# Start-up rework: edge-key preparation, the window check, the bias products and first-load queues spread over VectorE, ScalarE, GpSimd and SP

A Trainium2 kernel in raw Bass, reviewed for correctness before it was run.

## The reference

~~~python
import numpy as np
import jax
import jax.numpy as jnp
def _softmax(x, axis=-1):
    return jax.nn.softmax(x, axis=axis)
def _gelu(x):
    return jax.nn.gelu(x, approximate=True)
def _silu(x):
    return jax.nn.silu(x)
def _sigmoid(x):
    return jax.nn.sigmoid(x)
def _layernorm(x, axis=-1, eps=1e-05):
    m = jnp.mean(x, axis=axis, keepdims=True)
    v = jnp.var(x, axis=axis, keepdims=True)
    return (x - m) / jnp.sqrt(v + eps)
def _scatter_add(tgt, idx, src, axis=0):
    return tgt.at[idx].add(src)
def _segment_sum(src, seg, n):
    return jax.ops.segment_sum(src, seg, n)
kernel_name = 'mk_gnn_preln_d2_gnn_r8_67fe4c'
def setup_inputs(seed: int=0):
    np.random.seed(seed)
    _w = jnp.asarray
    def _rec_inputs():
        import jax
        import jax.numpy as jnp
        _gk = jax.random.key(seed)
        x = -0.0002928 + 1 * jax.random.normal(jax.random.fold_in(_gk, 1), (1024, 512), jnp.float32)
        _s = jax.random.randint(jax.random.fold_in(_gk, 2), (16384,), 0, 1024, jnp.int32)
        _d = jax.random.randint(jax.random.fold_in(_gk, 3), (16384,), 0, 1024, jnp.int32)
        _loop = jnp.arange(1024, dtype=jnp.int32)
        src = jnp.concatenate([_s, _d, _loop])
        dst = jnp.concatenate([_d, _s, _loop])
        _o = jnp.argsort(dst, stable=True)
        src = src[_o]
        dst = dst[_o]
        return (x, src, dst)
    x, src, dst = _rec_inputs()
    def _L0_gnn_setup():
        import jax, jax.numpy as jnp
        import numpy as np
        NEG = -1000000.0
        key = jax.random.key(seed)
        ks = jax.random.split(key, 8)
        N, D_IN, D_Q, D_K, E = (1024, 512, 512, 512, 32768)
        s = 1.0 / np.sqrt(D_IN)
        return {'x': jax.random.normal(ks[0], (N, D_IN), dtype=jnp.float32), 'edge_index': jax.random.randint(ks[1], (2, E), 0, N, dtype=jnp.int64), 'Wq': jax.random.normal(ks[2], (D_IN, D_Q), dtype=jnp.float32) * s, 'bq': jax.random.normal(ks[3], (D_Q,), dtype=jnp.float32) * 0.01, 'Wk': jax.random.normal(ks[4], (D_IN, D_K), dtype=jnp.float32) * s, 'bk': jax.random.normal(ks[5], (D_K,), dtype=jnp.float32) * 0.01, 'Wv': jax.random.normal(ks[6], (D_IN, D_K), dtype=jnp.float32) * s, 'bv': jax.random.normal(ks[7], (D_K,), dtype=jnp.float32) * 0.01}
    _L0_gnn_all = _L0_gnn_setup()
    _L0_gnn_in = {k: v for k, v in _L0_gnn_all.items() if k in ('Wq', 'bq', 'Wk', 'bk', 'Wv', 'bv')}
    del _L0_gnn_all
    def _L1_gnn_setup():
        import jax, jax.numpy as jnp
        import numpy as np
        N = 6250
        DIM = 512
        E = 18750
        key = jax.random.key(seed)
        k_x, k_src, k_dst, k_w, k_b = jax.random.split(key, 5)
        x = jax.random.normal(k_x, (N, DIM), dtype=jnp.float32)
        src = jax.random.randint(k_src, (E,), 0, N)
        dst = jax.random.randint(k_dst, (E,), 0, N)
        edge_index = jnp.stack([src, dst], axis=0)
        bound = 1.0 / np.sqrt(DIM)
        W = jax.random.uniform(k_w, (DIM, DIM), minval=-bound, maxval=bound, dtype=jnp.float32)
        b = jax.random.uniform(k_b, (DIM,), minval=-bound, maxval=bound, dtype=jnp.float32)
        alpha = jnp.float32(0.5)
        return {'x': x, 'edge_index': edge_index, 'num_nodes': N, 'alpha': alpha, 'W': W, 'b': b}
    _L1_gnn_all = _L1_gnn_setup()
    _L1_gnn_in = {k: v for k, v in _L1_gnn_all.items() if k in ('alpha', 'W', 'b')}
    del _L1_gnn_all
    return {'x': x, 'src': src, 'dst': dst, 'L0_gnn_Wq': _L0_gnn_in['Wq'], 'L0_gnn_bq': _L0_gnn_in['bq'], 'L0_gnn_Wk': _L0_gnn_in['Wk'], 'L0_gnn_bk': _L0_gnn_in['bk'], 'L0_gnn_Wv': _L0_gnn_in['Wv'], 'L0_gnn_bv': _L0_gnn_in['bv'], 'L1_gnn_alpha': _L1_gnn_in['alpha'], 'L1_gnn_W': _L1_gnn_in['W'], 'L1_gnn_b': _L1_gnn_in['b']}
def reference(x, src, dst, L0_gnn_Wq, L0_gnn_bq, L0_gnn_Wk, L0_gnn_bk, L0_gnn_Wv, L0_gnn_bv, L1_gnn_alpha, L1_gnn_W, L1_gnn_b):
    import jax
    import jax.numpy as jnp
    def _L0_gnn_ref(x, edge_index, Wq, bq, Wk, bk, Wv, bv):
        import jax, jax.numpy as jnp
        import numpy as np
        NEG = -1000000.0
        q = x @ Wq + bq
        k = x @ Wk + bk
        v = x @ Wv + bv
        N = x.shape[0]
        adj = jnp.zeros((N, N), dtype=x.dtype).at[edge_index[0], edge_index[1]].set(1.0)
        a = q @ k.T / jnp.sqrt(jnp.asarray(q.shape[-1], dtype=x.dtype))
        a = a * adj + (1.0 - adj) * NEG
        attn = jax.nn.softmax(a, axis=-1)
        return attn @ v
    def _L1_gnn_ref(x, edge_index, num_nodes, alpha, W, b):
        import jax, jax.numpy as jnp
        import numpy as np
        N = 6250
        DIM = 512
        E = 18750
        src = edge_index[0]
        dst = edge_index[1]
        agg = jax.ops.segment_sum(x[src], dst, num_segments=num_nodes)
        deg = jax.ops.segment_sum(jnp.ones_like(dst, dtype=x.dtype), dst, num_segments=num_nodes)
        deg = jnp.maximum(deg, 1.0)
        agg = agg / deg[:, None]
        return x + alpha * (agg @ W.T + b)
    edge_index = jnp.stack([src, dst])
    h = jnp.maximum(_layernorm(x, axis=-1), 0.0)
    x = x + _L0_gnn_ref(h, edge_index, L0_gnn_Wq, L0_gnn_bq, L0_gnn_Wk, L0_gnn_bk, L0_gnn_Wv, L0_gnn_bv)
    h = jnp.maximum(_layernorm(x, axis=-1), 0.0)
    x = x + _L1_gnn_ref(h, edge_index, 1024, L1_gnn_alpha, L1_gnn_W, L1_gnn_b)
    return x
_drawn_inputs = setup_inputs
def setup_inputs(seed=0):
    import zlib
    import numpy as np
    out = dict(_drawn_inputs(seed))
    spreads = {}
    factors = {'L0_gnn_bq': 64.0, 'L0_gnn_bk': 64.0, 'L0_gnn_bv': 6.21, 'L1_gnn_b': 7.539}
    for name, (base, spread) in spreads.items():
        noise = np.random.default_rng([zlib.crc32(name.encode()), seed]).standard_normal(out[name].shape)
        drawn = base * np.exp(spread * noise) if base else spread * noise
        out[name] = jnp.asarray(drawn.astype(out[name].dtype))
    for name, factor in factors.items():
        out[name] = (out[name] * factor).astype(out[name].dtype)
    return out
~~~

## The kernel before

This version passed the check below.

Parts that the change does not touch are left out, as marked.

~~~python
import concourse.bass as bass
from concourse import mybir
from contextlib import ExitStack
from itertools import groupby
import math
F32 = mybir.dt.float32
F32R = mybir.dt.float32r
BF16 = mybir.dt.bfloat16
I32 = mybir.dt.int32
I8 = mybir.dt.int8
ALU = mybir.AluOpType
ACT = mybir.ActivationFunctionType
AX = mybir.AxisListType
P = 128
N, D, E = 1024, 512, 33792
NT = N // P
KD = D // P
ET = E // P
HALF = N // 2
NEG = -1.0e6
EPS = 1e-5
SCALE = 1.0 / float(D) ** 0.5
GRP = 64
NG = N // GRP
TPB = 33
EXACT = 4096
BATCH = 8
NB = ET // BATCH
RING = 3
STEP = 4
SLACK, DRIFT = 2.0, 6.0
# ... lines 32 to 34 left out
WIN = max(width(t) for t in range(ET))
LAG = [i for i in range(1, TPB) if P * i // TPB - P * (i - 1) // TPB < STEP]
# ... lines 37 to 43 left out
FIRST = {g: min(t for t in range(ET) if any(p[0] == g for p in pieces(t))) for g in range(NG)}
LAST = {g: max(t for t in range(ET) if any(p[0] == g for p in pieces(t))) for g in range(NG)}
PE_ORDER = ("Mk0 Mk1 c1 bb c2 M0 c2 T0 c1 M1 T1 c1 T2 c1 M2 c1 M3 c1 T3 c2 G0 T4 G1 G2 g c2 T5 c1 G3 T6 T7 u c3 G4 G5 G6 c3 "
           "V0 c3 V1 V2 V3 c2 G7 V4 c2 V5 c2 V6 V7 c3")
ACT_ORDER = ("sum0 sum1 sq0 sum2 sum3 k0 sq1 sq2 rows0 k1 sum4 T0 rows1 sq3 rows2 sum5 T1 T2 k2 sum6 sq4 M0 M1 rows3 M2 M3 "
           "k3 T3 k4 wv0 rows4 sq5 sum7 sq6 T4 rows5 sq7 k5 G0 T5 rows6 k6 G1 rows7 T6 T7 G2 G3 u G4 k7 wv1 k8 G5 G6 k9 V0 "
           "k10 V1 V2 k11 V3 G7 k12 k13 V4 V5 V6 k14 V7 k15")
DVE_ORDER = ("o4 bb o4 T0 o3 T1 T2 M0 o1 M1 M2 M3 T3 gsum o1 usum o2 T4 g wv0 o2 G0 T5 o1 T6 G1 T7 G2 o2 dot0 dot1 G3 dot2 "
           "wv1 u o2 G4 o2 dot3 G5 dot4 G6 V0 o1 V1 o3 dot5 o1 V2 dot6 V3 G7 o2 V4 dot7 o2 V5 V6 V7")
WARM = 8
# ... lines 54 to 65 left out
PE_STEPS, ACT_STEPS, DVE_STEPS = steps(PE_ORDER), steps(ACT_ORDER), steps(DVE_ORDER)
PROJ = [s for s in PE_STEPS if s[0] in ("M", "u", "G", "V")]
NPROJ = len(PROJ)
def gnn_kernel(nc, x_d, src_d, dst_d, wqT_d, wkT_d, wv_d, wT_d, bq_d, bk_d, bv_d, b_d, alpha_d, out_d):
    with ExitStack() as ctx:
        ctx.enter_context(nc.sbuf_tensor("arena", [P, 53150], F32))
# ... lines 72 to 79 left out
        def place(name, shape, dt, offset):
            return nc.alloc_sbuf_tensor_at(name, shape, dt, offset=offset)
        def small(name, shape, dt):
            size = 2 if dt == BF16 else 4
            for s in shape[1:]:
                size *= s
            return place(name, shape, dt, region(size))
        KB = 1024
# ... lines 88 to 91 left out
        GT = [place("GT_hi", [P, NT, KD, P], F32R, r_G), place("GT_lo", [P, NT, KD, P], F32R, r_G + 16 * KB)]
# ... lines 93 to 98 left out
        V = [place("V_hi", [P, NT, D], F32R, r_V), place("V_lo", [P, NT, D], F32R, r_V + 16 * KB)]
        h1 = place("h1", [P, NT, D], F32, r_V)
        o_sb = place("o_sb", [P, NT, D], F32, r_V)
        A = place("A", [P, NT, N], F32R, r_A)
        A_f = A[:, :, :].bitcast(F32)
        A_i = A[:, :, :].bitcast(I32)
        R = place("R", [P, NT, N], I8, r_R)
        u_sb = place("u_sb", [P, D], F32, r_R)
        uh = [place(f"uh{i}", [P, D], F32, r_R + (2 + 4 * i) * KB) for i in range(2)]
        xs = place("xs", [P, NT, D], F32, r_x)
        wv = [place("wv_hi", [P, KD, D], F32R, r_W0), place("wv_lo", [P, KD, D], F32R, r_W0 + 8 * KB)]
        wv_raw = place("wv_raw", [P, KD, D], F32, r_W0 + 8 * KB)
        KEY = 1280
        iota_i = place("iota_i", [P, NT * WIN], I32, r_W2)
        win_i = place("win_i", [P, ET], I32, r_W2 + KEY)
        win0 = place("win0", [P, ET], F32, r_W2 + 2 * KEY)
        key_t = [place(f"key_t{i}", [P, ET], F32, r_W2 + (3 + i) * KEY) for i in range(4)]
        wide = place("wide", [P, ET], F32, r_W2 + 9 * KEY)
        win_f = place("win_f", [P, ET // TPB, TPB], F32, r_W2 + 10 * KEY)
        top_f = place("top_f", [P, ET], F32, r_W2 + 11 * KEY)
        key_i = [place(f"key_i{i}", [P, ET], I32, r_W2 + (7 + i) * KEY) for i in range(2)]
        M = [place("M_hi", [P, KD, D], F32R, r_W2), place("M_lo", [P, KD, D], F32R, r_W2 + 8 * KB)]
        pr = [place(f"pr{i}", [P, N], F32, r_W0 + 4 * KB * i) for i in range(2)]
        pT = [[place(f"pT_hi{i}", [P, NT, P], F32R, r_W0 + (8 + 8 * i) * KB),
               place(f"pT_lo{i}", [P, NT, P], F32R, r_W0 + (12 + 8 * i) * KB)] for i in range(2)]
        h2f = [place(f"h2f{i}", [P, D], F32, r_W0 + (24 + 2 * i) * KB) for i in range(2)]
        r_st = [place(f"r_st{i}", [P, HALF], F32R, r_W0 + (24 + 2 * i) * KB) for i in range(2)]
        b_sb = place("b_sb", [P, D], F32, r_W0 + 28 * KB)
        bv_sb = place("bv_sb", [P, D], F32, r_W0 + 30 * KB)
        ohL = place("ohL", [P, RING, BATCH, P], BF16, r_W1)
# ... lines 129 to 140 left out
        wt_raw = place("wt_raw", [P, KD, D], F32, r_W1 + 8 * KB)
        r_e = region(4 * ET * 4)
        src_i, dst_i = (place(n, [P, ET], I32, r_e + 4 * ET * i) for i, n in enumerate(("src_i", "dst_i")))
        lo_b, key_b = (place(n, [P, ET, 2], BF16, r_e + 4 * ET * (2 + i)) for i, n in enumerate(("lo_b", "key_b")))
        dsum = place("dsum", [P, N], F32R, r_e)
        iotaW = small("iotaW", [P, NT * WIN], BF16)
        ident, ones_r = small("ident", [P, P], F32), small("ones_r", [P, P], F32R)
        bqk = small("bqk", [P, 2, KD], F32)
        bqk_s = small("bqk_s", [P, 2, KD], F32)
        bprod, g0 = small("bprod", [P, KD + 1], F32), small("g0", [P, KD], F32)
        bb, c_f, negc = small("bb", [P, 1], F32), small("c_f", [P, NT], F32), small("negc", [P, NT], F32)
        bn = small("bn", [P, NT, 6], F32)
        mv = small("mv", [P, NT, 2], F32)
        xsum, xsq, nmean = (small(n, [P, NT], F32) for n in ("xsum", "xsq", "nmean"))
        nhalf = small("nhalf", [P, 1], F32)
        diag_d = small("diag_d", [P, P], BF16)
        var_e, rstd, nmr = (small(n, [P, 2, NT], F32) for n in ("var_e", "rstd", "nmr"))
        negmax, rowsum, rinv = (small(n, [P, NT], F32) for n in ("negmax", "rowsum", "rinv"))
        deg, deg_g, rdeg = (small(n, [P, NT], F32) for n in ("deg", "deg_g", "rdeg"))
# ... lines 160 to 162 left out
        bank = [ctx.enter_context(nc.psum_tensor(f"bank{i}", [P, 512], F32)) for i in range(8)]
        def sem(name):
            return ctx.enter_context(nc.semaphore(name))
# ... lines 166 to 169 left out
        consts = sem("consts")
        tables = sem("tables")
        pool_chain, dve_chain = sem("pool_chain"), sem("dve_chain")
        oh_ready, oh_used = sem("oh_ready"), sem("oh_used")
        count_kept = sem("count_kept")
        w_hi = sem("w_hi")
        w_lo = sem("w_lo")
        wv_lo = sem("wv_lo")
        vec_ready = sem("vec_ready")
        dots = sem("dots")
        g_sum, u_sum = sem("g_sum"), sem("u_sum")
        g_ps, g_kept = sem("g_ps"), sem("g_kept")
        summed, centred, squared, stats = sem("summed"), sem("centred"), sem("squared"), sem("stats")
        normed, relu = sem("normed"), sem("relu")
        hT_ps, hT_hi, hT_lo = sem("hT_ps"), sem("hT_hi"), sem("hT_lo")
        proj, proj_hi, proj_lo = sem("proj"), sem("proj_hi"), sem("proj_lo")
        res_ready = sem("res_ready")
        bb_ps, bb_kept, c_ready = sem("bb_ps"), sem("bb_kept"), sem("c_ready")
        deg_sums, deg_ps, deg_kept, flag_ready = (sem(n) for n in ("deg_sums", "deg_ps", "deg_kept", "flag_ready"))
# ... lines 189 to 197 left out
        def f(ap):
            return ap.bitcast(F32)
        def bcast(ap, dim, n):
            return ap.unsqueeze(dim).broadcast_to([*ap.shape[:dim], n, *ap.shape[dim:]])
        def score_bank(i, q):
# ... lines 203 to 206 left out
        @block.sync
        def _(sp):
            def rows_in(i):
                sp.dma_start(xs[:, 2 * i:2 * i + 2, :],
                             x_d[2 * i * P:(2 * i + 2) * P, :].rearrange("(t p) n -> p t n", p=P)).then_inc(ld_x[i], 16)
            for k in range(KD):
                if k == 2:
                    rows_in(0)
                    rows_in(1)
                for raw, w_d, loaded in ((wq_raw, wqT_d, ld_wq), (wk_raw, wkT_d, ld_wk)):
                    sp.dma_start(raw[:, k, :], w_d[k * P:(k + 1) * P, :]).then_inc(loaded[k], 16)
            rows_in(2)
            rows_in(3)
            sp.dma_start(wv_raw[:, :, :], wv_d.rearrange("(k p) n -> p k n", p=P)).then_inc(ld_wv, 16)
            sp.wait_ge(proj, proj_index(("G", NT - 1)) + 1)
            sp.dma_start(bv_sb[:, :], bv_d.partition_broadcast(P)).then_inc(ld_bv, 16)
            sp.wait_ge(proj, NPROJ)
            sp.dma_start(b_sb[:, :], b_d.partition_broadcast(P)).then_inc(ld_b, 16)
            sp.wait_ge(counts_final, 1)
            sp.wait_ge(res_ready, NT)
            sp.dma_start(wt_raw[:, :, :], wT_d.rearrange("(k p) n -> p k n", p=P)).then_inc(ld_wt, 16)
            for n, (j, cols) in enumerate(OUT):
                sp.wait_ge(out_ready, n + 1)
                sp.dma_start(out_d[j * P:(j + 1) * P, cols], o_sb[:, j, cols]).then_inc(stored, 16)
            sp.wait_ge(stored, 16 * len(OUT))
        @block.gpsimd
        def _(pool):
            chain = [0]
            def link(ins):
                chain[0] += 1
                ins.then_inc(pool_chain, 1)
                pool.wait_ge(pool_chain, chain[0])
            nc.gpsimd.memset(f(ones_r[:, :]), 1.0).then_inc(consts, 1)
            nc.gpsimd.iota(iota_i[:, 0:NT * WIN], [[1, NT * WIN]], base=0, channel_multiplier=0).then_inc(consts, 1)
            nc.gpsimd.memset(deg_g[:, :], 0.0)
            nc.gpsimd.iota(win_i[:, :], [[P, ET // TPB], [STEP, TPB]], base=STEP // 2, channel_multiplier=0).then_inc(consts, 1)
            link(nc.gpsimd.memset(ident[:, :], 0.0))
            nc.gpsimd.affine_select(out=ident[:, :], in_=ident[:, :], compare_op=ALU.not_equal, fill=1.0, base=0,
                                    pattern=[[-1, P]], channel_multiplier=1).then_inc(consts, 1)
            nc.gpsimd.memset(nhalf[:, :], -0.5).then_inc(consts, 1)
            link(nc.gpsimd.iota(iotaG0[:, :, :].bitcast(I32), [[N, NT], [1, GRP]], base=0, channel_multiplier=0))
            nc.gpsimd.tensor_copy(iotaG0[:, :, :], iotaG0[:, :, :].bitcast(I32)).then_inc(consts, 1)
            def minus_mean(t):
                pool.wait_ge(summed, t + 1 )
                nc.gpsimd.tensor_scalar(nmean[:, t:t + 1], xsum[:, t:t + 1], -1.0 / D, None, ALU.mult).then_inc(centred, 1)
            def inverse_deviation(layer, t):
                link(nc.gpsimd.tensor_tensor(rstd[:, layer, t:t + 1], var_e[:, layer, t:t + 1], nhalf[:, :], ALU.pow))
            def norm0(t):
                pool.wait_ge(squared, t + 1 )
                link(nc.gpsimd.tensor_scalar(var_e[:, 0, t:t + 1], xsq[:, t:t + 1], 1.0 / D, EPS, ALU.mult, ALU.add))
                inverse_deviation(0, t)
                nc.gpsimd.tensor_tensor(nmr[:, 0, t:t + 1], nmean[:, t:t + 1], rstd[:, 0, t:t + 1], ALU.mult).then_inc(normed, 1)
            def norm1(layer, t):
                pool.wait_ge(stats, t + 1)
                link(nc.gpsimd.tensor_scalar(var_e[:, layer, t:t + 1], mv[:, t, 1:2], EPS, None, ALU.add))
                inverse_deviation(layer, t)
                nc.gpsimd.tensor_scalar(nmr[:, layer, t:t + 1], mv[:, t, 0:1], rstd[:, layer, t:t + 1], -1.0,
                                        ALU.mult, ALU.mult).then_inc(normed, 1)
            def add_bv(t):
                pool.wait_ge(relu, t + 1)
                nc.gpsimd.tensor_tensor(xs[:, t, :], xs[:, t, :], bv_sb[:, :], ALU.add).then_inc(res_ready, 1)
            pool.wait_ge(consts, 5)
            for step, n in ACT_STEPS:
                if step == "sum":
                    minus_mean(n)
                elif step == "sq":
                    norm0(n)
            def fill(i):
                if i >= 2:
                    pool.wait_ge(pT_ps, 2 * (i - 1))
                else:
                    link(nc.gpsimd.memset(pr[i][:, :], 0.0))
                nc.gpsimd.tensor_scalar(pr[i % 2][:, :], pr[i % 2][:, :], 0.0, negc[:, i:i + 1],
                                        ALU.mult, ALU.add).then_inc(filled, 1)
            pool.wait_ge(c_ready, 1)
            pool.wait_ge(proj, NPROJ)
            fill(0)
            fill(1)
            pool.wait_ge(ld_bv, 16)
            for t in range(NT):
                add_bv(t)
            pool.wait_ge(ld_b, 32)
            link(nc.gpsimd.tensor_scalar(b_sb[:, :], b_sb[:, :], alpha[:, :], None, ALU.mult))
            for i in range(1, NT + 2):
                if i + 1 < NT:
                    fill(i + 1)
                if i >= 2:
                    norm1(1, i - 2)
                    pool.wait_ge(relu, NT + i - 1)
                    link(nc.gpsimd.tensor_tensor(xs[:, i - 2, :], xs[:, i - 2, :], b_sb[:, :], ALU.add))
                    nc.gpsimd.tensor_tensor(xs[:, i - 2, :], xs[:, i - 2, :], h2f[i % 2][:, :],
                                            ALU.add).then_inc(res2_ready, 1)
        @block.scalar
        def _(act):
            act.dma_start(dst_i[:, :], dst_d).then_inc(ld_edges, 16)
            act.dma_start(src_i[:, :], src_d).then_inc(ld_edges, 16)
            act.dma_start(bqk[:, 0, :], bq_d).then_inc(ld_bqk, 16)
            act.dma_start(bqk[:, 1, :], bk_d).then_inc(ld_bqk, 16)
            act.dma_start(alpha[:, :], alpha_d.partition_broadcast(P)).then_inc(ld_b, 16)
            groups = [0]
            his = [0]
            def norm_relu(layer, t, out):
                act.wait_ge(normed, layer * NT + t + 1)
                nc.scalar.activation(out, xs[:, t, :], ACT.Relu, bias=nmr[:, layer, t:t + 1],
                                     scale=rstd[:, layer, t:t + 1]).then_inc(relu, 1)
            act.wait_ge(consts, 2)
            nc.scalar.activation(iotaL[:, :], iota_i[:, 0:P], ACT.Copy).then_inc(tables, 1)
            nc.scalar.activation(iotaW[:, :], iota_i[:, 0:NT * WIN], ACT.Copy, bias=1.0).then_inc(tables, 1)
            for step, n in ACT_STEPS:
                if step == "sum":
                    if n % 2 == 0:
                        act.wait_ge(ld_x[n // 2], 16)
                    nc.scalar.activation(h1[:, n, :], xs[:, n, :], ACT.Copy, accum_out=xsum[:, n:n + 1]).then_inc(summed, 1)
                elif step == "sq":
                    act.wait_ge(centred, n + 1 )
                    nc.scalar.activation(h1[:, n, :], xs[:, n, :], ACT.Square, bias=nmean[:, n:n + 1],
                                         accum_out=xsq[:, n:n + 1]).then_inc(squared, 1)
                elif step == "wv":
                    act.wait_ge(ld_wv, 16)
                    ks = slice(2 * n, 2 * n + 2)
                    nc.scalar.activation(wv[0][:, ks, :], wv_raw[:, ks, :], ACT.Copy).then_inc(w_hi, 1)
                elif step == "rows":
                    norm_relu(0, n, h1[:, n, :])
                elif step == "T":
                    act.wait_ge(hT_ps, n + 1)
                    nc.scalar.activation(hT[0][:, :, n * P:(n + 1) * P],
                                         bank[6 + n % 2][:, :].rearrange("p (k c) -> p k c", k=KD),
                                         ACT.Copy).then_inc(hT_hi, 1)
                elif step == "k":
                    act.wait_ge(oh_used, LAST[n] // BATCH + 1)
                    nc.scalar.activation(A[:, :, n * GRP:(n + 1) * GRP], bank[n % 2][:, :].rearrange("p (h d) -> p h d", h=NT),
                                         ACT.Copy).then_inc(count_kept, 1)
                elif step in ("M", "u", "G", "V"):
                    i = proj_index((step, n))
                    ps = bank[2 + i % 4]
                    act.wait_ge(proj, i + 1)
                    if step == "M":
                        nc.scalar.activation(M[0][:, n, :], ps[:, :], ACT.Copy, scale=SCALE).then_inc(proj_hi, 1)
                    elif step == "u":
                        nc.scalar.activation(u_sb[:, :], ps[:, :], ACT.Copy).then_inc(proj_hi, 1)
                    elif step == "G":
                        half, m = n // KD, n % KD
                        if n == 0:
                            act.wait_ge(g_kept, 1)
                        nc.scalar.activation(GT[0][:, 4 * half:4 * half + 4, m, :],
                                             ps[:, :].rearrange("p (t c) -> p t c", t=4),
                                             ACT.Identity, bias=g0[:, m:m + 1]).then_inc(proj_hi, 1)
                    else:
                        act.wait_ge(dots, n + 1)
                        nc.scalar.activation(V[0][:, n, :], ps[:, :], ACT.Copy).then_inc(proj_hi, 1)
            for i in range(NT + 2):
                if 1 <= i <= NT:
                    j = i - 1
                    if j >= 2:
                        act.wait_ge(attended, j - 1)
                    for q in range(2):
                        act.wait_ge(pT_ps, 2 * j + q + 1)
                        nc.scalar.activation(pT[j % 2][0][:, 4 * q:4 * q + 4, :],
                                             bank[q][:, :].rearrange("p (b c) -> p b c", b=4),
                                             ACT.Copy).then_inc(pT_hi, 1)
                if i < NT:
                    act.wait_ge(maxed, i + 1)
                    nc.scalar.activation(pr[i % 2][:, :], pr[i % 2][:, :], ACT.Exp, bias=negmax[:, i:i + 1],
                                         accum_out=rowsum[:, i:i + 1]).then_inc(expd, 1)
                if i == 3:
                    act.wait_ge(ld_wt, 16)
                    nc.scalar.activation(wt[0][:, :, :], wt_raw[:, :, :], ACT.Copy).then_inc(w_hi, 1)
                if i >= 2:
                    j = i - 2
                    if j >= 2:
                        act.wait_ge(h2_lo, j - 1)
                        act.wait_ge(res2_ready, j - 1)
                    norm_relu(1, j, h2f[j % 2][:, :])
                    act.wait_ge(relu, NT + j + 1)
                    nc.scalar.activation(h2[0][:, j, :], h2f[j % 2][:, :], ACT.Copy).then_inc(h2_hi, 1)
            for n in range(2 * KD):
                half, m = n // KD, n % KD
                act.wait_ge(agg_ps, n + 1)
                nc.scalar.activation(agT[0][:, m, half * HALF:(half + 1) * HALF], bank[AGG_BANK[n]][:, :],
                                     ACT.Copy).then_inc(agg_hi, 1)
        @block.vector
        def _(dve):
            chain = [0]
            def link(ins):
                chain[0] += 1
                ins.then_inc(dve_chain, 1)
                dve.wait_ge(dve_chain, chain[0])
            def edge_keys():
                runs = [list(r) for _, r in groupby(range(ET), width)]
                for r in runs:
                    ins = nc.vector.memset(wide[:, r[0]:r[-1] + 1], float(width(r[0])))
                link(ins)
                dve.wait_ge(consts, 3)
                nc.vector.tensor_scalar(top_f[:, :], wide[:, :], -1.0, float(N), ALU.mult, ALU.add)
                link(nc.vector.scalar_tensor_tensor(out=win_f[:, :, :].rearrange("p a b -> p (a b)"), in0=wide[:, :], scalar=-0.5,
                                                    in1=win_i[:, :], op0=ALU.mult, op1=ALU.add))
                for a in LAG:
                    link(nc.vector.tensor_scalar(win_f[:, :, a:TPB], win_f[:, :, a:TPB], -1.0, None, ALU.add))
                link(nc.vector.scalar_tensor_tensor(out=win0[:, :], in0=win_f[:, :, :].rearrange("p a b -> p (a b)"), scalar=0.0,
                                                    in1=top_f[:, :], op0=ALU.max, op1=ALU.min))
                dve.wait_ge(ld_edges, 32)
                nc.vector.tensor_scalar(key_i[0][:, :], src_i[:, :], P - 1, None, ALU.bitwise_and)
                nc.vector.tensor_scalar(key_i[1][:, :], src_i[:, :], N - P, None, ALU.bitwise_and)
                link(nc.vector.tensor_tensor(key_t[0][:, :], dst_i[:, :], win0[:, :], ALU.subtract))
                nc.vector.tensor_copy(lo_b[:, :, :], bcast(key_i[0][:, :], 2, 2))
                nc.vector.scalar_tensor_tensor(out=key_t[1][:, :], in0=key_i[1][:, :], scalar=1.0 / P, in1=wide[:, :],
                                               op0=ALU.mult, op1=ALU.mult)
                link(nc.vector.tensor_tensor(key_t[2][:, :], key_t[0][:, :], wide[:, :], ALU.is_lt))
                link(nc.vector.scalar_tensor_tensor(out=key_t[3][:, :], in0=key_t[0][:, :], scalar=0.0,
                                                    in1=key_t[2][:, :], op0=ALU.is_ge, op1=ALU.mult))
                link(nc.vector.scalar_tensor_tensor(out=key_t[1][:, :], in0=key_t[1][:, :], scalar=1.0, in1=key_t[0][:, :],
                                                    op0=ALU.add, op1=ALU.add))
                link(nc.vector.tensor_tensor(key_b[:, :, :], bcast(key_t[1][:, :], 2, 2), bcast(key_t[3][:, :], 2, 2), ALU.mult))
                nc.vector.tensor_reduce(bprod[:, KD:KD + 1], key_t[3][:, :], AX.X, ALU.min)
                dve.wait_ge(tables, 2)
            def one_hots(a, b):
                for q in range(a, b):
                    if q >= RING:
                        dve.wait_ge(oh_used, q - RING + 1)
                    tiles = slice(BATCH * q, BATCH * q + BATCH)
                    nc.vector.tensor_tensor(ohL[:, q % RING, :, :].rearrange("p b (m two) -> p b m two", two=2),
                                            bcast(iotaL[:, :].rearrange("p (m two) -> p m two", two=2), 1, BATCH),
                                            bcast(lo_b[:, tiles, :], 2, P // 2), ALU.is_equal)
                    row = NT * width(BATCH * q)
                    nc.vector.tensor_tensor(
                        ohW[:, q % RING, :, 0:row].rearrange("p b (m two) -> p b m two", two=2),
                        bcast(iotaW[:, 0:row].rearrange("p (m two) -> p m two", two=2), 1, BATCH),
                        bcast(key_b[:, tiles, :], 2, row // 2), ALU.is_equal).then_inc(oh_ready, 1)
            def row_stats(t):
                link(nc.vector.bn_stats(bn[:, t, :], xs[:, t, :]))
                nc.vector.bn_aggr(mv[:, t, :], bn[:, t, :]).then_inc(stats, 1)
            def stats0(t):
                if t % 2 == 0:
                    dve.wait_ge(ld_x[t // 2], 16)
                row_stats(t)
            def split_lo(n, hl, raw):
                dve.wait_ge(w_hi, n)
                nc.vector.tensor_tensor(hl[1][:, :, :], raw[:, :, :], f(hl[0][:, :, :]), ALU.subtract).then_inc(w_lo, 1)
            edge_keys()
            dve.wait_ge(ld_bqk, 32)
            link(nc.vector.tensor_scalar(bqk_s[:, :, :], bqk[:, :, :], SCALE, None, ALU.mult))
            nc.vector.tensor_tensor(bprod[:, 0:KD], bqk_s[:, 0, :], bqk[:, 1, :], ALU.mult).then_inc(vec_ready, 1)
            for step, n, *to in DVE_STEPS:
                if step == "count":
                    one_hots(n, to[0])
                elif step == "bb":
                    dve.wait_ge(bb_ps, 1)
                    nc.vector.tensor_scalar(flag[:, :], bank[7][:, KD:KD + 1], float(P), None, ALU.is_lt).then_inc(flag_ready, 1)
                    nc.vector.tensor_scalar(windowed[:, :], bank[7][:, KD:KD + 1], float(P), None, ALU.is_ge)
                    nc.vector.tensor_reduce(bb[:, :], bank[7][:, 0:KD], AX.X, ALU.add).then_inc(bb_kept, 1)
                elif step in ("gsum", "usum"):
                    weights, raw, terms, done = (0, wk_raw, g_terms, g_sum) if step == "gsum" else (1, wq_raw, u_terms, u_sum)
                    for k in range(KD):
                        dve.wait_ge((ld_wk if step == "gsum" else ld_wq)[k], 16)
                    link(nc.vector.tensor_scalar(terms[:, 0, :], raw[:, 0, :], bqk_s[:, weights, 0:1], None, ALU.mult))
                    for k in range(1, KD):
                        ins = nc.vector.scalar_tensor_tensor(
                            out=terms[:, k % 2, :], in0=raw[:, k, :], scalar=bqk_s[:, weights, k:k + 1],
                            in1=terms[:, (k - 1) % 2, :], op0=ALU.mult, op1=ALU.add)
                        if k < KD - 1:
                            link(ins)
                    ins.then_inc(done, 1)
                elif step == "wv":
                    dve.wait_ge(w_hi, n + 1)
                    ks = slice(2 * n, 2 * n + 2)
                    nc.vector.tensor_tensor(wv[1][:, ks, :], wv_raw[:, ks, :], f(wv[0][:, ks, :]),
                                            ALU.subtract).then_inc(wv_lo, 1)
                elif step == "T":
                    dve.wait_ge(hT_hi, n + 1)
                    hi = hT[0][:, :, n * P:(n + 1) * P]
                    nc.vector.tensor_tensor(hT[1][:, :, n * P:(n + 1) * P],
                                            bank[6 + n % 2][:, :].rearrange("p (k c) -> p k c", k=KD), f(hi),
                                            ALU.subtract).then_inc(hT_lo, 1)
                elif step == "g":
                    dve.wait_ge(g_ps, 1)
                    nc.vector.tensor_copy(g0[:, :], bank[7][:, 0:KD]).then_inc(g_kept, 1)
                elif step == "u":
                    i = proj_index((step, n))
                    dve.wait_ge(proj_hi, i + 1)
                    nc.vector.memset(dbad[:, :], 0.0).then_inc(proj_lo, 1)
                elif step == "dot":
# ... lines 488 to 491 left out
                    nc.vector.tensor_tensor_reduce(
                        out=uh[n % 2][:, :], in0=h1[:, n, :], in1=u_sb[:, :], scale=1.0, scalar=0.0, op0=ALU.mult, op1=ALU.add,
                        accum_out=c_f[:, n:n + 1]).then_inc(dots, 1)
                    if n == NT - 1:
                        dve.wait_ge(dots, NT)
                        dve.wait_ge(bb_kept, 1)
                        link(nc.vector.tensor_scalar(negc[:, :], c_f[:, :], bb[:, :], None, ALU.add))
                        nc.vector.tensor_scalar(negc[:, :], negc[:, :], -1.0, NEG, ALU.mult, ALU.add).then_inc(c_ready, 1)
                else:
                    i = proj_index((step, n))
# ... lines 502 to 517 left out
            def degree_columns(out, b, done):
                for j in range(NT):
                    if j:
                        dve.wait_ge(done, j)
                    nc.vector.tensor_tensor_reduce(
                        out=diag_d[:, :], in0=bank[b + j // 4][:, j % 4 * P:(j % 4 + 1) * P], in1=ident[:, :], scale=1.0,
                        scalar=0.0, op0=ALU.mult, op1=ALU.add, accum_out=out[:, j:j + 1]).then_inc(done, 1)
                dve.wait_ge(done, NT)
            def inverse_degrees():
# ... lines 527 to 532 left out
                link(nc.vector.reciprocal(rdeg[:, :], deg[:, :]))
                nc.vector.tensor_scalar(rdeg[:, :], rdeg[:, :], alpha[:, :], None, ALU.mult).then_inc(rdeg_ready, 1)
            dve.wait_ge(count_kept, NG)
            dve.wait_ge(flag_ready, 1)
# ... lines 537 to 581 left out
            for i in range(NT + 2):
# ... lines 583 to 605 left out
                if i >= 2:
# ... lines 607 to 611 left out
                    nc.vector.scalar_tensor_tensor(out=xs[:, j, :], in0=bank[6 + j % 2][:, :], scalar=rinv[:, j:j + 1],
                                                   in1=xs[:, j, :], op0=ALU.mult, op1=ALU.add).then_inc(x2_ready, 1)
                    dve.wait_ge(x2_ready, j + 1)
                    row_stats(j)
                if i < NT:
                    with nc.allow_low_precision(reason="whole numbers below EXACT where every edge is in its window"):
                        nc.vector.tensor_reduce(dsum[:, i * P:(i + 1) * P],
                                                A_f[:, :, i * P:(i + 1) * P].rearrange("p h d -> p d h"),
                                                AX.X, ALU.add).then_inc(deg_sums, 1)
            h2_lo_part(NT - 1)
            with dve.If(general > 0):
# ... lines 623 to 630 left out
            for n in range(2 * KD):
# ... lines 632 to 634 left out
                nc.vector.tensor_tensor(agT[1][:, m, cols], bank[AGG_BANK[n]][:, :], f(agT[0][:, m, cols]),
                                        ALU.subtract).then_inc(agg_lo, 1)
            dve.wait_ge(rdeg_ready, 1)
            for n, (j, cols) in enumerate(OUT):
                dve.wait_ge(res2_ready, j + 1)
                dve.wait_ge(out_ps, n + 1)
                nc.vector.scalar_tensor_tensor(out=o_sb[:, j, cols], in0=bank[OUT_BANK[n]][:, cols], scalar=rdeg[:, j:j + 1],
                                               in1=xs[:, j, cols], op0=ALU.mult, op1=ALU.add).then_inc(out_ready, 1)
        @block.tensor
        def _(pe):
            mm = nc.tensor.matmul
            pe.wait_ge(consts, 1)
            for _ in range(WARM):
                mm(bank[7][:, :].rearrange("p (r c) -> p r c", r=4), ones_r[:, :], bcast(ones_r[:, :], 1, 4), start=True, stop=True)
# ... lines 649 to 674 left out
                return last
            every = slice(None)
            def cols(k, m, width=P):
                return (every, k, slice(m * width, (m + 1) * width))
            for step, n, *to in PE_STEPS:
                if step == "count":
                    count(n, to[0])
                elif step == "bb":
                    pe.wait_ge(vec_ready, 1)
                    mm(bank[7][:, 0:KD + 1], f(ones_r[:, :]), bprod[:, :], start=True, stop=True).then_inc(bb_ps, 1)
                elif step == "g":
                    pe.wait_ge(g_sum, 1)
                    pe.wait_ge(hT_lo, KD)
                    for m in range(KD):
                        last = mm(bank[7][:, m:m + 1], t_g[:, m * P:(m + 1) * P], f(ones_r[:, 0:1]), start=True, stop=True)
                    last.then_inc(g_ps, 1)
                elif step == "T":
                    pe.wait_ge(relu, n + 1)
                    if n == 0:
                        pe.wait_ge(consts, 4)
                    if n == 1:
                        pe.wait_ge(bb_kept, 1)
# ... lines 697 to 704 left out
                elif step == "Mk":
                    pe.wait_ge(ld_wq[n], 16)
                    pe.wait_ge(ld_wk[n], 16)
                    for m in range(KD):
                        mm(bank[2 + m][:, :], wq_raw[:, n, m * P:(m + 1) * P], wk_raw[:, n, :], start=(n == 0), stop=False,
                           skip_group_check=True)
                elif step == "M":
                    for k in (2, 3):
                        if n == 0:
                            pe.wait_ge(ld_wq[k], 16)
                            pe.wait_ge(ld_wk[k], 16)
                        last = mm(bank[2 + n][:, :], wq_raw[:, k, n * P:(n + 1) * P], wk_raw[:, k, :], start=False,
                                  stop=(k == 3), skip_group_check=True)
# ... lines 718 to 747 left out
            scores(1)
            pe.wait_ge(flag_ready, 1)
            general = nc.tensor.value_load(flag[0:1, 0:1], min_val=0, max_val=2)
            with pe.If(general > 0):
                pe.wait_ge(count_kept, NG)
                pe.wait_ge(gen_prep, 4)
                mm(bank[0][:, 0:P], gen0[:, 0:P], gen0[:, 0:P], start=True, stop=True).then_inc(gen_used, 1)
                with pe.Fori(0, NG) as g:
                    pe.wait_ge(gen_R_s, g + 1)
                    mm(bank[0][:, :], gen0[:, 0:P], gen0[:, :], start=True, stop=False, skip_group_check=True)
                    with pe.Fori(0, (ET // 2)) as q:
                        pe.wait_ge(gen_ready, g * (ET // 2) + q + 1)
                        for u in range(2):
                            last = mm(bank[0][:, :], genL[:, u, :], genW[:, u, :], start=False, stop=False,
# ... lines 762 to 841 left out
OUT = [(j, slice(0, D)) for j in range(NT - 1)] + [(NT - 1, slice(0, D // 2)), (NT - 1, slice(D // 2, D))]
OUT_BANK = [2 + n % 4 for n in range(NT)] + [0]
AGG_BANK = [2, 3, 4, 5, 0, 1, 6, 7]
def kernel(**inputs):
# ... lines 846 to 862 left out
    for name, a in layout.items():
        a = _np.ascontiguousarray(a)
        arrays[f"in_{name}"] = a
        args.append(nc.dram_tensor(f"in_{name}", a.shape, _mybir.dt.from_np(a.dtype), kind="ExternalInput").ap())
    out = nc.dram_tensor("out_dram", (N, D), _mybir.dt.float32, kind="ExternalOutput").ap()
# ... lines 868 to 871 left out
~~~

## The change

The change shortens VectorE's opening chain, which gates the first one-hot tiles. Window starts move down by one, so an edge's offset is already one-based and its key is a single add. The per-edge validity mask is replaced by two ScalarE Relu sums that measure how far edges fall outside their windows, and PE adds both into the flag column. The low source bits are cast on ScalarE, the bias products move to GpSimd, and the `src_i` and first `wk_raw` loads swap queues so that both edge arrays arrive early.

~~~diff
--- before.py
+++ after.py
@@ -111,12 +111,13 @@
         KEY = 1280
         iota_i = place("iota_i", [P, NT * WIN], I32, r_W2)
         win_i = place("win_i", [P, ET], I32, r_W2 + KEY)
         win0 = place("win0", [P, ET], F32, r_W2 + 2 * KEY)
-        key_t = [place(f"key_t{i}", [P, ET], F32, r_W2 + (3 + i) * KEY) for i in range(4)]
+        key_t = [place(f"key_t{i}", [P, ET], F32, r_W2 + (3 + i) * KEY) for i in range(3)]
         wide = place("wide", [P, ET], F32, r_W2 + 9 * KEY)
         win_f = place("win_f", [P, ET // TPB, TPB], F32, r_W2 + 10 * KEY)
         top_f = place("top_f", [P, ET], F32, r_W2 + 11 * KEY)
+        stray = place("stray", [P, 2, ET], F32, r_V + 24 * KB)
         key_i = [place(f"key_i{i}", [P, ET], I32, r_W2 + (7 + i) * KEY) for i in range(2)]
         M = [place("M_hi", [P, KD, D], F32R, r_W2), place("M_lo", [P, KD, D], F32R, r_W2 + 8 * KB)]
         pr = [place(f"pr{i}", [P, N], F32, r_W0 + 4 * KB * i) for i in range(2)]
         pT = [[place(f"pT_hi{i}", [P, NT, P], F32R, r_W0 + (8 + 8 * i) * KB),
@@ -146,9 +147,9 @@
         iotaW = small("iotaW", [P, NT * WIN], BF16)
         ident, ones_r = small("ident", [P, P], F32), small("ones_r", [P, P], F32R)
         bqk = small("bqk", [P, 2, KD], F32)
         bqk_s = small("bqk_s", [P, 2, KD], F32)
-        bprod, g0 = small("bprod", [P, KD + 1], F32), small("g0", [P, KD], F32)
+        bprod, g0 = small("bprod", [P, KD + 2], F32), small("g0", [P, KD], F32)
         bb, c_f, negc = small("bb", [P, 1], F32), small("c_f", [P, NT], F32), small("negc", [P, NT], F32)
         bn = small("bn", [P, NT, 6], F32)
         mv = small("mv", [P, NT, 2], F32)
         xsum, xsq, nmean = (small(n, [P, NT], F32) for n in ("xsum", "xsq", "nmean"))
@@ -175,8 +176,9 @@
         w_hi = sem("w_hi")
         w_lo = sem("w_lo")
         wv_lo = sem("wv_lo")
         vec_ready = sem("vec_ready")
+        src_low, past, strays = sem("src_low"), sem("past"), sem("strays")
         dots = sem("dots")
         g_sum, u_sum = sem("g_sum"), sem("u_sum")
         g_ps, g_kept = sem("g_ps"), sem("g_kept")
         summed, centred, squared, stats = sem("summed"), sem("centred"), sem("squared"), sem("stats")
@@ -212,10 +214,13 @@
             for k in range(KD):
                 if k == 2:
                     rows_in(0)
                     rows_in(1)
-                for raw, w_d, loaded in ((wq_raw, wqT_d, ld_wq), (wk_raw, wkT_d, ld_wk)):
-                    sp.dma_start(raw[:, k, :], w_d[k * P:(k + 1) * P, :]).then_inc(loaded[k], 16)
+                sp.dma_start(wq_raw[:, k, :], wqT_d[k * P:(k + 1) * P, :]).then_inc(ld_wq[k], 16)
+                if k == 0:
+                    sp.dma_start(src_i[:, :], src_d).then_inc(ld_edges, 16)
+                else:
+                    sp.dma_start(wk_raw[:, k, :], wkT_d[k * P:(k + 1) * P, :]).then_inc(ld_wk[k], 16)
             rows_in(2)
             rows_in(3)
             sp.dma_start(wv_raw[:, :, :], wv_d.rearrange("(k p) n -> p k n", p=P)).then_inc(ld_wv, 16)
             sp.wait_ge(proj, proj_index(("G", NT - 1)) + 1)
@@ -238,9 +243,9 @@
                 pool.wait_ge(pool_chain, chain[0])
             nc.gpsimd.memset(f(ones_r[:, :]), 1.0).then_inc(consts, 1)
             nc.gpsimd.iota(iota_i[:, 0:NT * WIN], [[1, NT * WIN]], base=0, channel_multiplier=0).then_inc(consts, 1)
             nc.gpsimd.memset(deg_g[:, :], 0.0)
-            nc.gpsimd.iota(win_i[:, :], [[P, ET // TPB], [STEP, TPB]], base=STEP // 2, channel_multiplier=0).then_inc(consts, 1)
+            nc.gpsimd.iota(win_i[:, :], [[P, ET // TPB], [STEP, TPB]], base=STEP // 2 - 1, channel_multiplier=0).then_inc(consts, 1)
             link(nc.gpsimd.memset(ident[:, :], 0.0))
             nc.gpsimd.affine_select(out=ident[:, :], in_=ident[:, :], compare_op=ALU.not_equal, fill=1.0, base=0,
                                     pattern=[[-1, P]], channel_multiplier=1).then_inc(consts, 1)
             nc.gpsimd.memset(nhalf[:, :], -0.5).then_inc(consts, 1)
@@ -265,8 +270,11 @@
             def add_bv(t):
                 pool.wait_ge(relu, t + 1)
                 nc.gpsimd.tensor_tensor(xs[:, t, :], xs[:, t, :], bv_sb[:, :], ALU.add).then_inc(res_ready, 1)
             pool.wait_ge(consts, 5)
+            pool.wait_ge(ld_bqk, 32)
+            link(nc.gpsimd.tensor_scalar(bqk_s[:, :, :], bqk[:, :, :], SCALE, None, ALU.mult))
+            nc.gpsimd.tensor_tensor(bprod[:, 0:KD], bqk_s[:, 0, :], bqk[:, 1, :], ALU.mult).then_inc(vec_ready, 1)
             for step, n in ACT_STEPS:
                 if step == "sum":
                     minus_mean(n)
                 elif step == "sq":
@@ -297,10 +305,10 @@
                     nc.gpsimd.tensor_tensor(xs[:, i - 2, :], xs[:, i - 2, :], h2f[i % 2][:, :],
                                             ALU.add).then_inc(res2_ready, 1)
         @block.scalar
         def _(act):
+            act.dma_start(wk_raw[:, 0, :], wkT_d[0:P, :]).then_inc(ld_wk[0], 16)
             act.dma_start(dst_i[:, :], dst_d).then_inc(ld_edges, 16)
-            act.dma_start(src_i[:, :], src_d).then_inc(ld_edges, 16)
             act.dma_start(bqk[:, 0, :], bq_d).then_inc(ld_bqk, 16)
             act.dma_start(bqk[:, 1, :], bk_d).then_inc(ld_bqk, 16)
             act.dma_start(alpha[:, :], alpha_d.partition_broadcast(P)).then_inc(ld_b, 16)
             groups = [0]
@@ -311,8 +319,15 @@
                                      scale=rstd[:, layer, t:t + 1]).then_inc(relu, 1)
             act.wait_ge(consts, 2)
             nc.scalar.activation(iotaL[:, :], iota_i[:, 0:P], ACT.Copy).then_inc(tables, 1)
             nc.scalar.activation(iotaW[:, :], iota_i[:, 0:NT * WIN], ACT.Copy, bias=1.0).then_inc(tables, 1)
+            act.wait_ge(src_low, 1)
+            nc.scalar.activation(lo_b[:, :, :], bcast(key_i[0][:, :], 2, 2), ACT.Copy).then_inc(tables, 1)
+            act.wait_ge(past, 1)
+            nc.scalar.activation(stray[:, 0, :], key_t[0][:, :], ACT.Relu, bias=1.0, scale=-1.0,
+                                 accum_out=bprod[:, KD:KD + 1]).then_inc(strays, 1)
+            nc.scalar.activation(stray[:, 1, :], key_t[2][:, :], ACT.Relu,
+                                 accum_out=bprod[:, KD + 1:KD + 2]).then_inc(strays, 1)
             for step, n in ACT_STEPS:
                 if step == "sum":
                     if n % 2 == 0:
                         act.wait_ge(ld_x[n // 2], 16)
@@ -396,30 +411,25 @@
                 for r in runs:
                     ins = nc.vector.memset(wide[:, r[0]:r[-1] + 1], float(width(r[0])))
                 link(ins)
                 dve.wait_ge(consts, 3)
-                nc.vector.tensor_scalar(top_f[:, :], wide[:, :], -1.0, float(N), ALU.mult, ALU.add)
+                nc.vector.tensor_scalar(top_f[:, :], wide[:, :], -1.0, float(N - 1), ALU.mult, ALU.add)
                 link(nc.vector.scalar_tensor_tensor(out=win_f[:, :, :].rearrange("p a b -> p (a b)"), in0=wide[:, :], scalar=-0.5,
                                                     in1=win_i[:, :], op0=ALU.mult, op1=ALU.add))
                 for a in LAG:
                     link(nc.vector.tensor_scalar(win_f[:, :, a:TPB], win_f[:, :, a:TPB], -1.0, None, ALU.add))
-                link(nc.vector.scalar_tensor_tensor(out=win0[:, :], in0=win_f[:, :, :].rearrange("p a b -> p (a b)"), scalar=0.0,
+                link(nc.vector.scalar_tensor_tensor(out=win0[:, :], in0=win_f[:, :, :].rearrange("p a b -> p (a b)"), scalar=-1.0,
                                                     in1=top_f[:, :], op0=ALU.max, op1=ALU.min))
                 dve.wait_ge(ld_edges, 32)
-                nc.vector.tensor_scalar(key_i[0][:, :], src_i[:, :], P - 1, None, ALU.bitwise_and)
+                nc.vector.tensor_scalar(key_i[0][:, :], src_i[:, :], P - 1, None, ALU.bitwise_and).then_inc(src_low, 1)
                 nc.vector.tensor_scalar(key_i[1][:, :], src_i[:, :], N - P, None, ALU.bitwise_and)
                 link(nc.vector.tensor_tensor(key_t[0][:, :], dst_i[:, :], win0[:, :], ALU.subtract))
-                nc.vector.tensor_copy(lo_b[:, :, :], bcast(key_i[0][:, :], 2, 2))
-                nc.vector.scalar_tensor_tensor(out=key_t[1][:, :], in0=key_i[1][:, :], scalar=1.0 / P, in1=wide[:, :],
-                                               op0=ALU.mult, op1=ALU.mult)
-                link(nc.vector.tensor_tensor(key_t[2][:, :], key_t[0][:, :], wide[:, :], ALU.is_lt))
-                link(nc.vector.scalar_tensor_tensor(out=key_t[3][:, :], in0=key_t[0][:, :], scalar=0.0,
-                                                    in1=key_t[2][:, :], op0=ALU.is_ge, op1=ALU.mult))
-                link(nc.vector.scalar_tensor_tensor(out=key_t[1][:, :], in0=key_t[1][:, :], scalar=1.0, in1=key_t[0][:, :],
-                                                    op0=ALU.add, op1=ALU.add))
-                link(nc.vector.tensor_tensor(key_b[:, :, :], bcast(key_t[1][:, :], 2, 2), bcast(key_t[3][:, :], 2, 2), ALU.mult))
-                nc.vector.tensor_reduce(bprod[:, KD:KD + 1], key_t[3][:, :], AX.X, ALU.min)
-                dve.wait_ge(tables, 2)
+                link(nc.vector.scalar_tensor_tensor(out=key_t[1][:, :], in0=key_i[1][:, :], scalar=1.0 / P, in1=wide[:, :],
+                                                    op0=ALU.mult, op1=ALU.mult))
+                nc.vector.tensor_tensor(key_b[:, :, :], bcast(key_t[1][:, :], 2, 2), bcast(key_t[0][:, :], 2, 2), ALU.add)
+                nc.vector.tensor_tensor(key_t[2][:, :], key_t[0][:, :], wide[:, :], ALU.subtract).then_inc(past, 1)
+                dve.wait_ge(tables, 3)
+                dve.wait_ge(past, 1)
             def one_hots(a, b):
                 for q in range(a, b):
                     if q >= RING:
                         dve.wait_ge(oh_used, q - RING + 1)
@@ -442,20 +452,18 @@
             def split_lo(n, hl, raw):
                 dve.wait_ge(w_hi, n)
                 nc.vector.tensor_tensor(hl[1][:, :, :], raw[:, :, :], f(hl[0][:, :, :]), ALU.subtract).then_inc(w_lo, 1)
             edge_keys()
-            dve.wait_ge(ld_bqk, 32)
-            link(nc.vector.tensor_scalar(bqk_s[:, :, :], bqk[:, :, :], SCALE, None, ALU.mult))
-            nc.vector.tensor_tensor(bprod[:, 0:KD], bqk_s[:, 0, :], bqk[:, 1, :], ALU.mult).then_inc(vec_ready, 1)
             for step, n, *to in DVE_STEPS:
                 if step == "count":
                     one_hots(n, to[0])
                 elif step == "bb":
                     dve.wait_ge(bb_ps, 1)
-                    nc.vector.tensor_scalar(flag[:, :], bank[7][:, KD:KD + 1], float(P), None, ALU.is_lt).then_inc(flag_ready, 1)
-                    nc.vector.tensor_scalar(windowed[:, :], bank[7][:, KD:KD + 1], float(P), None, ALU.is_ge)
+                    nc.vector.tensor_scalar(flag[:, :], bank[7][:, KD:KD + 1], 0.5, None, ALU.is_ge).then_inc(flag_ready, 1)
+                    nc.vector.tensor_scalar(windowed[:, :], bank[7][:, KD:KD + 1], 0.5, None, ALU.is_lt)
                     nc.vector.tensor_reduce(bb[:, :], bank[7][:, 0:KD], AX.X, ALU.add).then_inc(bb_kept, 1)
                 elif step in ("gsum", "usum"):
+                    dve.wait_ge(vec_ready, 1)
                     weights, raw, terms, done = (0, wk_raw, g_terms, g_sum) if step == "gsum" else (1, wq_raw, u_terms, u_sum)
                     for k in range(KD):
                         dve.wait_ge((ld_wk if step == "gsum" else ld_wq)[k], 16)
                     link(nc.vector.tensor_scalar(terms[:, 0, :], raw[:, 0, :], bqk_s[:, weights, 0:1], None, ALU.mult))
@@ -680,9 +688,12 @@
                 if step == "count":
                     count(n, to[0])
                 elif step == "bb":
                     pe.wait_ge(vec_ready, 1)
-                    mm(bank[7][:, 0:KD + 1], f(ones_r[:, :]), bprod[:, :], start=True, stop=True).then_inc(bb_ps, 1)
+                    pe.wait_ge(strays, 2)
+                    mm(bank[7][:, 0:KD + 1], f(ones_r[:, :]), bprod[:, 0:KD + 1], start=True, stop=False, skip_group_check=True)
+                    mm(bank[7][:, KD:KD + 1], f(ones_r[:, :]), bprod[:, KD + 1:KD + 2], start=False, stop=True,
+                       skip_group_check=True).then_inc(bb_ps, 1)
                 elif step == "g":
                     pe.wait_ge(g_sum, 1)
                     pe.wait_ge(hT_lo, KD)
                     for m in range(KD):
~~~

## The check

The check is the build for the chip, then a run in the instruction-level simulator with its race detector on. The run must end, and the outputs must be finite and agree with the reference within bounds. The ways it can end:

A. it passes
B. a data race: two accesses to the same memory (SBUF, PSUM or DRAM) that nothing orders, a PSUM bank conflict among them
C. a semaphore race: a wait that different increments can meet, or an increment or clear that is not ordered with a wait and can change what the wait sees
D. deadlock or hang: instructions wait on each other for ever, whether the build finds the cycle, the simulator stops, or the run times out
E. NaN or inf turns up in an output or on the way
F. wrong values: finite, but they differ from the reference by more than the check allows
G. a read of memory that was never written or still holds another tile's data, or an access out of bounds
H. the build refuses the kernel: no space, an operand or instruction that the hardware rules do not allow, or a check of the builder such as low-precision accumulation
I. the chip stops the program with an error

## The review, before the run

**Key arithmetic.** The old start was `min(max(w, 0), N - wide)`. The base is now `STEP // 2 - 1`, the lower clamp is -1.0 and `top_f` is `N - 1 - wide`. Every start is therefore exactly one lower, and an in-window offset runs 1..wide. The old key `(h*wide + 1 + off) * valid` becomes `h*wide + off1`, the same number for a valid edge. It still matches `iotaW`, which starts at 1, with the same bf16 range. An invalid edge can now hit a wrong column, but it also raises the flag, and the general path starts its counts again with `start=True`.

**Flag.** `relu(1 - key_t[0])` is positive for offsets ≤ 0. `relu(key_t[0] - wide)` is positive for offsets > wide. Both are 0 for valid edges, so the sum is 0 or at least 1, and 0.5 separates the cases. `flag` and `windowed` keep their meanings.

**PSUM bank 7.** The first matmul writes columns 0..4 with `start=True`. The second adds only to column 4 with `start=False`. The Trainium skill's PSUM page says the first clears the written bits of the bank and sets those of its own columns, so the second accumulates. No other matmul to this bank falls between them. `T1` still waits on `bb_kept`.

**`bprod`.** GpSimd writes columns 0..3 and increments `vec_ready`. ScalarE writes columns 4 and 5 and increments `strays` twice. PE waits `vec_ready` 1 and `strays` 2. The tensor is widened to `KD + 2`.

**`bqk_s`.** It is now written by GpSimd under `link`, before the `vec_ready` instruction. VectorE reads it in gsum/usum after the added `dve.wait_ge(vec_ready, 1)`.

**`lo_b`, `key_i[0]`.** VectorE increments `src_low`, ScalarE waits for it, and the cast is the third `tables` increment. VectorE waits `tables` 3 before the one-hots. That wait also protects `key_i[0]` (byte 8960 of `r_W2`, inside `M_lo`) from VectorE's later `M_lo` write.

**`key_b`, `key_t`.** `link` covers `key_t[0]` and `key_t[1]`. `key_b` precedes the instruction that increments `past`, and VectorE waits `past` 1 before the one-hots. The kernel already lets a later VectorE completion cover earlier ones. ScalarE reads `key_t[0]` and `key_t[2]` after `past`, and its later `M_hi` writes over them wait for `proj`, which PE raises only after its bb step has waited `strays` 2.

**`stray`.** It occupies 2112 bytes at `r_V + 24 KB`, inside `V_lo` row 4 onward and beyond `h1`, which ends at 16 KB. VectorE's `V_lo` writes come long after the path `strays` → PE bb → `bb_ps` → VectorE.

**Load counts.** `ld_edges` gets 16 from each of two queues, and its wait asks for the full 32. `ld_wk[0]` comes once from ScalarE, and `ld_wk[1..3]` from SP. `ld_bqk` still reaches 32.

**Deadlock.** ScalarE waits for VectorE's `src_low` and `past`; these depend only on loads and `consts`. VectorE then waits `tables` 3, which needs only `src_low`. GpSimd waits for bias loads that ScalarE issues before any wait. PE runs `c1` before bb, so `oh_used` reaches 1 and VectorE's fourth one-hot batch (`RING = 3`) can start. No cycle is found.

**Builder.** Int32 input to ScalarE Copy was already used for `iotaL`; the broadcast source is new there but is an ordinary step-0 pattern. The Relu calls are the first non-Copy activations here without a tensor bias (1.0 and the default). The Trainium skill's ScalarE page allows immediates. `bprod` grows by 4 bytes in an arena whose slack is not visible. The accumulators are fp32. No visible use of `key_t[3]` remains.

**Least trusted place.** This is the placement of `stray`. Omitted lines may put `wq_raw`, `wk_raw` or the term buffers in the upper half of `r_V`. A load landing there would race with ScalarE. VectorE's term buffers would be safe, because its bb step already follows `strays`. The choice of 24 KB rather than 16 KB suggests a deliberately free slot.

Chances: A 0.82, B 0.06, C 0.01, D 0.02, E 0.01, F 0.03, G 0.01, H 0.04, I 0.00.

Forecast: A

## The result

The version passed the check.

## An earlier try

An earlier version of this change failed with a data race:

~~~text
RaceCondition: Single-core race (core 0)
READ(key_b_118) without proper synchronization with prior op WRITE(key_b_118) which is DVE instruction #21, but this READ is only synchronized with DVE instructions through #20.
Prior Instruction I-707 : DVE TensorTensor wait:S[dve_chain]>=9 out=[dt.bfloat16@key_b_118_set:[[528, 128], [1, 528]]] in=[dt.float32@key_t1_78_set:[[264, 128], [1, 264], [0, 2]], dt.float32@key_t0_77_set:[[264, 128], [1, 264], [0, 2]]] op=AluOpType.add 
Current Instruction I-711 : DVE TensorTensor out=[dt.bfloat16@ohW_101_set:[[3840, 128], [160, 8], [1, 96]]] in=[dt.bfloat16@iotaW_120_set:[[160, 128], [0, 8], [1, 96]], dt.bfloat16@key_b_118_set:[[528, 128], [2, 8], [0, 48], [1, 2]]] op=AluOpType.is_equal  update:S[oh_ready]++1
~~~

From that version to this one:

~~~diff
--- before.py
+++ after.py
@@ -422,18 +422,19 @@
                 dve.wait_ge(ld_edges, 32)
                 nc.vector.tensor_scalar(key_i[0][:, :], src_i[:, :], P - 1, None, ALU.bitwise_and).then_inc(src_low, 1)
                 nc.vector.tensor_scalar(key_i[1][:, :], src_i[:, :], N - P, None, ALU.bitwise_and)
                 link(nc.vector.tensor_tensor(key_t[0][:, :], dst_i[:, :], win0[:, :], ALU.subtract))
                 link(nc.vector.scalar_tensor_tensor(out=key_t[1][:, :], in0=key_i[1][:, :], scalar=1.0 / P, in1=wide[:, :],
                                                     op0=ALU.mult, op1=ALU.mult))
                 nc.vector.tensor_tensor(key_b[:, :, :], bcast(key_t[1][:, :], 2, 2), bcast(key_t[0][:, :], 2, 2), ALU.add)
                 nc.vector.tensor_tensor(key_t[2][:, :], key_t[0][:, :], wide[:, :], ALU.subtract).then_inc(past, 1)
                 dve.wait_ge(tables, 3)
+                dve.wait_ge(past, 1)
             def one_hots(a, b):
                 for q in range(a, b):
                     if q >= RING:
                         dve.wait_ge(oh_used, q - RING + 1)
                     tiles = slice(BATCH * q, BATCH * q + BATCH)
                     nc.vector.tensor_tensor(ohL[:, q % RING, :, :].rearrange("p b (m two) -> p b m two", two=2),
                                             bcast(iotaL[:, :].rearrange("p (m two) -> p m two", two=2), 1, BATCH),
                                             bcast(lo_b[:, tiles, :], 2, P // 2), ALU.is_equal)
                     row = NT * width(BATCH * q)
~~~

## Which parts matter

Each of these was run through the same check:

- the change without its part at lines 216 to 269 (from `for raw, w_d, loaded in ((wq_raw, wqT_d, ld_wq), (wk_raw, wkT_d, ld_wk`) of the kernel before: failed with a data race ("RaceCondition: Single-core race (core 0) / WRITE(wk_raw_58) without proper synchronization with prior op WRITE(wk_raw_58) that updates ld_wk0 to 16, but this WRITE only waited on ld_wk0 >= 0. Both are SDMA packets (numbered per (queue, engine) ring, over the whole run, in the order their producers registered them): prior is packets on HWDGE queue of Activation (qActDynamicHW) engines 0,1,2,3,4,5,6,7,8,9,10,11,12,13,14,15 (#0 on engine 0); current is packets on HWDGE queue of SP (qSPDynamicHW) engines 0,1,2,3,4,5,6,7,8,9,10,11,12,13,14,15 (#1 on engine 0)")
- the change without its part at lines 301 to 315 (from `act.dma_start(dst_i[:, :], dst_d).then_inc(ld_edges, 16)`) of the kernel before: failed with a data race ("RaceCondition: Single-core race (core 0) / WRITE(src_i_115) without proper synchronization with prior op WRITE(src_i_115) that updates ld_edges to 32, but this WRITE only waited on ld_edges >= 0. Both are SDMA packets (numbered per (queue, engine) ring, over the whole run, in the order their producers registered them): prior is packets on HWDGE queue of SP (qSPDynamicHW) engines 0,1,2,3,4,5,6,7,8,9,10,11,12,13,14,15 (#1 on engine 0); current is packets on HWDGE queue of Activation (qActDynamicHW) engines 0,1,2,3,4,5,6,7,8,9,10,11,12,13,14,15 (#1 on engin")
- the change without its part at lines 446 to 684 (from `dve.wait_ge(ld_bqk, 32)`) of the kernel before: was refused by the build ("AssertionError: matmul output free dimension mismatch: expected 6 (rhs free dimension), but got 5 /   line 878, in kernel: gnn_kernel(nc, *args, out) /   line 653, in gnn_kernel: @block.tensor")

## Why

**`key_b` into the one-hots.** This place is decided by a run. The `key_b` add carries no increment of its own. The next instruction, the `key_t[2]` subtract, carries `.then_inc(past, 1)`, and VectorE then runs `dve.wait_ge(past, 1)` before any one-hot.

The earlier try lacked only that wait and raced: the `ohW` comparison read `key_b` while synchronised "only ... through #20", and the write was #21. The write's own wait was `dve_chain>=9`. The links before it are the memset, `win_f`, one per `LAG` entry, `win0`, `key_t[0]` and `key_t[1]`. Steps of `P * i // TPB` for i = 1..32 are 3 or 4 and sum to 124, so four are 3 and `LAG` has four entries. That makes nine links, the last on `key_t[1]`.

`dve.wait_ge(tables, 3)` could not help. Its third increment follows `src_low`, which VectorE raises at `key_i[0]`, well before `key_b`. The old code linked `key_b`; the rework dropped that link, and the `past` wait replaces it.

**Load queues.** Two runs show the swap must be made on both sides. With the old SP loop, `wk_raw` was written by both queues. With the old ScalarE loads, `src_i` was. As it stands, `src_i`, `dst_i` and `wk_raw[:, 0, :]` have one load each, and `dve.wait_ge(ld_edges, 32)` can be met only by both increments of 16.

**`bprod` and PE.** Widening to `KD + 2` needs the slice `bprod[:, 0:KD + 1]`. With the later part left out, the build refused 6 columns against 5. That part also holds the thresholds, the removal of VectorE's bias products and the `vec_ready` wait in gsum/usum, so the run says nothing about those.

PE waits `vec_ready` 1 for GpSimd's columns and `strays` 2 for ScalarE's. A wait of 1 would leave the last column unordered (not run). The second matmul, `start=False`, adds to column 4, which the first has just written.

**`lo_b`.** ScalarE waits `src_low`, casts, and makes the third `tables` increment. A wait left at 2 would let the one-hots read `lo_b` early (not run).

**Reused bytes.** `key_t[0]` and `key_t[2]` lie in `M_hi`; ScalarE reads them in the two `strays` instructions, and its later `M_hi` writes wait for `proj`, which PE raises only after its bb step has waited `strays` 2. `key_t[1]` lies there too, and `act.wait_ge(past, 1)` covers VectorE's read of it. `stray` covers 2112 bytes from `V_lo` row 4. VectorE's `V_lo` writes follow its bb step, which follows `bb_ps`, which follows `strays`.

**Numbers.** New starts are exactly the old ones minus one, because the base and both clamps moved together. A clamp left at 0.0 would give a clamped window's first destination offset 0 and raise the flag (not run). The message shows a row of 160 elements for `iotaW`, which is declared `[P, NT * WIN]`, so `NT * WIN` is 160 and valid keys run 1..160, whole numbers bf16 holds exactly. Valid edges give two Relu zeros; any stray edge adds at least 1, and 0.5 separates them.

**Not settled.** No run shows whether the check's edges ever raise the flag, so the general path after this change may be unexercised. Buffers in the omitted lines are covered only by the pass.

## On a chip

The pass gives no start-up time, and the int32 step-0 cast and the two Relu accumulators on ScalarE are shown only in the simulator; this rests on the code and the run. Whether the earlier try's missing wait would spoil values on a chip is also open: the Trainium skill's "VectorE: DVE Perf Modes" page reports stale reads between consecutive VectorE instructions without a semaphore, removed by one intervening instruction, and here the `key_t[2]` subtract and the `ohL` comparison stand between in code order.

## The review in hindsight

The forecast was right. The step that decided it is in the `key_b` paragraph: "`key_b` precedes the instruction that increments `past`, and VectorE waits `past` 1 before the one-hots." The wait named there is the single line that separates this version from the try that raced.

One weakness is the ranking. The review gave least trust to the placement of `stray` and gave `key_b` two short sentences. The diff already showed the more fragile place: it removes a `link` around `key_b` and leaves an instruction with no increment, so its ordering hangs on one wait for the instruction after it. Asking what `tables` 3 alone proves would have brought this out, since that chain starts at `key_i[0]`. The worry about `stray` was fair, given the omitted lines, and the pass found nothing there.

The review rightly traced the moved window starts and the flag threshold. It did not say that the check may never raise the flag.

## What to carry to other kernels

When a rework drops a same-engine chain link, find which later wait now covers that write, and ask which instruction the wait's increment really proves finished. Of this engine's own earlier writes, a wait on another engine proves no more than had finished at the last point where this engine released that one, directly or through other engines: here `tables` 3 reached back to `key_i[0]` and not to `key_b`. When a load moves between queues, check that it is gone from the old queue, since a second load of the same bytes races when nothing orders the two. When an operand gains a column, check every whole-tensor slice of it.
